# A change to a kernel

A Trainium2 kernel in raw Bass. Each change is traced through the code before it is run; then its result is given, and at the end why.

## The inputs

From the reference program:

~~~python
kernel_name = 'mk_metaformer_d1_conv_nchw512_d042e2'
~~~

The reference program's inputs, by name, type and shape:

~~~text
x: float32 [8, 512, 32, 32]
L0_conv_Wq: float32 [512, 512]
L0_conv_bq: float32 [512]
L0_conv_Wk: float32 [512, 512]
L0_conv_bk: float32 [512]
L0_conv_Wv: float32 [512, 512]
L0_conv_bv: float32 [512]
L0_conv_Wo: float32 [512, 512]
L0_conv_bo: float32 [512]
L0_ffn_gate_weight: float32 [512, 16]
L0_ffn_w1: float32 [16, 512, 512]
L0_ffn_b1: float32 [16, 512]
L0_ffn_w2: float32 [16, 512, 512]
L0_ffn_b2: float32 [16, 512]
~~~

## The kernel

This version passes the check below. Parts that the changes do not touch are left out, as marked.

~~~python
from contextlib import ExitStack
import concourse.bass as bass
from concourse import mybir
F32 = mybir.dt.float32
F32R = mybir.dt.float32r
U32 = mybir.dt.uint32
ACT = mybir.ActivationFunctionType
ALU = mybir.AluOpType
AX = mybir.AxisListType
P = 128
B, C, N = 8, 512, 1024
NT = N // P
KC = C // P
H, D = 8, 64
PAIRS = H // 2
E, FF = 16, 512
CAP = N // E * 2
EPS1, EPS2 = 1e-6, 1e-5
UP = 2 * NT
UNITS = PAIRS * UP
BLOCKS = UNITS // 2
QC = 2 * P
RING = NT + PAIRS * 4 + 2 * UNITS
def ring_norm(i):
    return i
def ring_proj(p, r):
    return NT + 4 * p + (2 * (UP * p - 2) if p else 0) + r
def ring_probs(u, c):
    return NT + 4 * min(PAIRS, (u + 2) // UP + 1) + 2 * u + c
def split_weights_dram(nc):
    wqk = nc.dram_tensor("wqk_split", [PAIRS, P, 4, KC, P], F32).ap()
    wv = nc.dram_tensor("wv_split", [P, 2, KC, C], F32).ap()
    return wqk, wv
EARLY_AT = [50, 52, 54, 55, 57, 59]
EARLY_BLOCK = [24, 25, 26, 26, 27, 28]
WRAP = [("norm", 0), ("root", 0), ("t", 4), ("norm", 1), ("n2", 0), ("t", 5), ("norm", 2), ("n2", 1),
# ... lines 37 to 39 left out
RES_TILES = {5: [6, 7], 26: [0, 1], 27: [2], 28: [3, 4], 29: [5]}
HEAD_UNITS = NT
HEAD_BLOCKS = NT // 2
NORMS = H - 1 + HEAD_BLOCKS
def attention(nc, x, wT, b_row, b_col, gate, out, n2_dram, aff_dram, ident):
    wqk_dram, wv_dram = split_weights_dram(nc)
    rinv_rows = nc.dram_tensor("rinv_rows", [H - 1, N], F32).ap()
    with ExitStack() as ctx:
        def sb(name, shape, dt=F32):
            return ctx.enter_context(nc.sbuf_tensor(name, shape, dt))
        def sem(name):
            return ctx.enter_context(nc.semaphore(name))
        wqk = sb("wqk", [P, 4, KC, P], F32R)
        wo = sb("wo", [P, 2, KC, C], F32R)
        xt = sb("xt", [P, NT, C])
        nT = sb("nT", [P, 2, KC, N], F32R)
# ... lines 56 to 58 left out
        V = sb("V", [P, NT, PAIRS, 4, D], F32R)
        prob = sb("prob", [P, 2, N])
        tok = prob[:, :, :].rearrange("p a (s c) -> p (a s) c", c=C)
        PT = sb("PT", [P, 2, 2, NT, QC], F32R)
        w0 = PT[:, 0, 0, :, :].rearrange("p t q -> p (t q)").rearrange(
            "p (w k c) -> p w k c", w=4, k=KC)
        wv = PT[:, :, 1, :, :].rearrange("p h t q -> p h (t q)").rearrange(
            "p h (k c) -> p h k c", k=KC)
        oT = sb("oT", [P, KC, N])
        spare = sb("spare", [P, 2, C])
        def res(i):
            return oT[:, i // 2, (i % 2) * C:(i % 2) * C + C] if i < 6 else spare[:, i - 6, :]
        affT = oT[0:E, KC - 1, :]
        Rs = sb("Rs", [P, N])
        oHL = sb("oHL", [P, 2, QC])
        oS2 = sb("oS2", [P, 2, QC])
        n2T = Rs[:, :].rearrange("p (a k t) -> p a k t", a=2, k=KC)
        bv_bc = sb("bv_bc", [P, C])
        bo_bc = sb("bo_bc", [P, C])
        bqk = sb("bqk", [P, 2, KC])
# ... lines 79 to 91 left out
        aff = sb("aff", [P, NT, E])
        gmax = sb("gmax", [P, NT])
        gsum = sb("gsum", [P, NT])
        grec = sb("grec", [P, NT])
        unused = sb("unused", [P, 1])
        S = ctx.enter_context(nc.psum_tensor("S", [P, 2, N], F32))
        ring = ctx.enter_context(nc.psum_tensor("ring", [P, 2, 512], F32))
        O = ctx.enter_context(nc.psum_tensor("O", [P, 2, 512], F32))
        S4 = S[:, :, :].rearrange("p a (h n) -> p (a h) n", h=2)
        wv_raw_in = sem("wv_raw_in")
        wqk_raw_in = sem("wqk_raw_in")
# ... lines 103 to 131 left out
        ring_lo = sem("ring_lo")
        v_filled = sem("v_filled")
        v_sum = sem("v_sum")
# ... lines 135 to 141 left out
        pv_done = sem("pv_done")
        o_copied = sem("o_copied")
# ... lines 144 to 162 left out
        def all_images(engine, image):
            for b in range(B):
                image(b, b == B - 1)
        EARLY = 2 * (PAIRS - 1)
        QB = NT // 2
        PIECES = EARLY + QB
        def piece(j):
            if j < EARLY:
                return j // 2, slice(j % 2 * 512, j % 2 * 512 + 512)
            return PAIRS - 1, slice((j - EARLY) * QC, (j - EARLY) * QC + QC)
        def norms_of_piece(j):
            return 2 * (j // 2) + 2 if j < EARLY else H - 1 + (j - EARLY) + 1
        def staged(j, h):
            if j == 0:
                return kd[:, h, :, :].rearrange("p l n -> p (l n)")
            return qs[:, :, :].rearrange("p a n -> p (a n)") if h == 0 else wqk[:, :, :, :].rearrange(
                "p w k c -> p (w k c)")
        def flat(ap):
            return ap.rearrange("p a n -> p (a n)")
# ... lines 182 to 187 left out
            def load_x(j):
                for i in range(2):
                    sp.dma_start(xt[:, 4 * i:4 * i + 4, :],
                                 x[j, :, :].rearrange("(i p) c -> p i c", p=P)[:, 4 * i:4 * i + 4, :]
                                 ).then_inc(x_in[i], 16)
            def load_pair(p):
                sp.dma_start(wqk[:, :, :, :].bitcast(F32), wqk_dram[p]).then_inc(wqk_in, 16)
            def load_first_pair():
                sp.dma_start(w0.bitcast(F32), wqk_dram[0]).then_inc(w0_in, 16)
            def duplicate_k(j, p):
                for r in range(2):
                    sp.wait_ge(ring_lo, j * RING + ring_proj(p, r) + 1)
                    cols = slice(r * 512, r * 512 + 512)
                    for odd in range(2):
                        rows, other = slice(D * odd, D * odd + D), slice(D * (1 - odd), D * (1 - odd) + D)
                        sp.dma_start(kd[other, odd, :, cols].bitcast(F32),
                                     kd[rows, odd, :, cols].bitcast(F32)).then_inc(k_dup, 16)
# ... lines 205 to 237 left out
                def load_residual(k):
                    if k == 3:
                        sp.dma_start(spare[:, :, :], src[:, 6:8, :]).then_inc(res_in[k], 16)
                        return
                    sp.wait_ge(os_lo, b * PIECES + 2 * k + 2)
                    sp.dma_start(dst[:, k, :, :], src[:, 2 * k:2 * k + 2, :]).then_inc(res_in[k], 16)
                def spread_inverse(h):
                    row, units = rinv_rows[h:h + 1, :], slice(HEAD_UNITS * h, HEAD_UNITS * h + HEAD_UNITS)
                    odd = h % 2
                    sp.wait_ge(rinv_done, b * NORMS + h + 1)
                    sp.dma_start(row.rearrange("a (p u) -> p (a u)", p=P), rinv[:, units]).then_inc(rinv_out, 16)
                    sp.wait_ge(rinv_out, b * (16 * (H - 1)) + 16 * h + 16)
                    if h >= 2:
                        sp.wait_ge(o_norm, b * NORMS + h - 1)
                    sp.dma_start(Rs[D * odd:D * odd + D, :], row.broadcast_to([D, N])).then_inc(Rs_in[odd], 16)
# ... lines 253 to 289 left out
            def low_of_v(j):
                for i in range(NT):
                    pool.wait_ge(v_hi, j * NT + i + 1)
                    src = tok[:, i % 4, :].rearrange("p (a h d) -> p a h d", a=PAIRS, h=2)
                    nc.gpsimd.tensor_tensor(V[:, i, :, 1:3, :], src,
                                            V[:, i, :, 0:4:3, :].bitcast(F32), ALU.subtract).then_inc(v_lo, 1)
# ... lines 296 to 299 left out
                def low_of_output(j):
                    chunk, cols = piece(j)
                    pool.wait_ge(o_norm, b * NORMS + norms_of_piece(j))
                    pool.wait_ge(os_hi, b * PIECES + j + 1)
                    nc.gpsimd.tensor_tensor(oS[:, 1, chunk, cols], oT[:, chunk, cols],
                                            oS[:, 0, chunk, cols].bitcast(F32), ALU.subtract).then_inc(os_lo, 1)
                def add_bo(i):
                    pool.wait_ge(res_in[i // 2], b * 16 + 16)
                    nc.gpsimd.tensor_tensor(res(i), res(i), bo_bc[:, :], ALU.add).then_inc(xbo, 1)
                def tiles_added(m):
                    return sum(len(v) for k, v in RES_TILES.items() if k <= m)
                def pieces_split(m):
                    return sum(k - 2 < m for k in EARLY_BLOCK) + max(0, m - (BLOCKS - QB))
                def norms_made(m):
                    return m // HEAD_BLOCKS if m <= BLOCKS - HEAD_BLOCKS else H - 1 + m - (BLOCKS - HEAD_BLOCKS)
# ... lines 315 to 357 left out
        def _(act):
            def root(n, count, tiles):
                act.wait_ge(ve_done[n], count + 1)
                nc.scalar.activation(std[:, n, tiles], ve[:, n, tiles], ACT.Sqrt).then_inc(std_done[n], 1)
            def high_of_norm(j, i):
                k = ring_norm(i)
                act.wait_ge(ring_filled, j * RING + k + 1)
                nc.scalar.activation(nT[:, 0, :, i * P:(i + 1) * P],
                                     ring[:, k % 2, :].rearrange("p (k t) -> p k t", k=KC),
                                     ACT.Copy).then_inc(ring_hi, 1)
            def high_of_v(j, i):
                act.wait_ge(v_sum, j * NT + i + 1)
                src = tok[:, i % 4, :].rearrange("p (a h d) -> p a h d", a=PAIRS, h=2)
                nc.scalar.activation(V[:, i, :, 0:4:3, :], src, ACT.Copy).then_inc(v_hi, 1)
            def high_of_proj(j, p, r0=0, r1=4):
                for r in range(r0, r1):
                    k = ring_proj(p, r)
                    act.wait_ge(ring_filled, j * RING + k + 1)
                    cols = slice((r % 2) * 512, (r % 2) * 512 + 512)
                    for odd in range(2):
                        rows = slice(D * odd, D * odd + D)
                        dst = kd[rows, odd, 0, cols] if r < 2 else qs[rows, odd, cols]
                        nc.scalar.activation(dst, ring[rows, k % 2, :], ACT.Identity,
                                             bias=bqk[rows, 1 - r // 2, p:p + 1]).then_inc(ring_hi if odd else even_hi, 1)
            def exponentials(j, s):
                act.wait_ge(max_done, j * UNITS + s + 1)
                nc.scalar.activation(prob[:, s % 2, :], S[:, s % 2, :], ACT.Exp, bias=nmax[:, s:s + 1],
                                     accum_out=rsum[:, s:s + 1]).then_inc(exp_done, 1)
            def high_of_probs(j, u):
                for c in range(2):
                    k = ring_probs(u, c)
                    act.wait_ge(ring_filled, j * RING + k + 1)
                    if u // 2 >= 2 and u % 2 == 0 and c == 0:
                        act.wait_ge(pv_done, j * BLOCKS + u // 2 - 1)
                    nc.scalar.activation(PT[:, 0, u // 2 % 2, 4 * c:4 * c + 4, u % 2 * P:u % 2 * P + P],
                                         ring[:, k % 2, :].rearrange("p (m q) -> p m q", m=4),
                                         ACT.Copy).then_inc(ring_hi, 1)
            def high_of_weights(w):
                raw, hi, _, scale = splits[w]
                nc.scalar.activation(hi, raw, ACT.Copy, scale=scale).then_inc(w_hi, 1)
            act.wait_ge(ones_set, 1)
            nc.scalar.activation(unused[:, :], ones[:, 0:1], ACT.Sqrt)
# ... lines 400 to 423 left out
            def image(b, last):
                def high_of_output(j):
                    chunk, cols = piece(j)
                    act.wait_ge(o_norm, b * NORMS + norms_of_piece(j))
                    nc.scalar.activation(oS[:, 0, chunk, cols], oT[:, chunk, cols], ACT.Copy).then_inc(os_hi, 1)
                def copy_output(m):
                    act.wait_ge(pv_done, b * BLOCKS + m + 1)
                    if m >= BLOCKS - HEAD_BLOCKS:
                        cols = slice(m % HEAD_BLOCKS * QC, m % HEAD_BLOCKS * QC + QC)
                        nc.scalar.activation(Rs[D:2 * D, cols], O[D:2 * D, m % 2, QC:2 * QC], ACT.Copy)
                    if m >= 2:
                        act.wait_ge(o_sum, b * BLOCKS + m - 1)
                    nc.scalar.activation(oHL[:, m % 2, :], O[:, m % 2, 0:QC], ACT.Copy).then_inc(o_copied, 1)
                for s in range(3, UNITS + 1):
                    act.wait_ge(ring_filled, b * RING + ring_probs(s - 3, 1) + 1)
                    exponentials(b, s - 1)
                    if s < UNITS and s % UP == 0:
                        high_of_proj(b, s // UP)
                    if s >= 8 and s % 2 == 0:
                        copy_output((s - 8) // 2)
                    high_of_probs(b, s - 2)
                    if s in EARLY_AT:
                        high_of_output(EARLY_AT.index(s))
                high_of_probs(b, UNITS - 1)
                high_of_output(EARLY)
                copy_output(BLOCKS - 3)
                if not last:
                    root(0, b + 1, slice(0, NT))
                copy_output(BLOCKS - 2)
                high_of_output(EARLY + 1)
                copy_output(BLOCKS - 1)
                high_of_output(EARLY + 2)
# ... lines 456 to 465 left out
                    high_of_proj(b + 1, 0, 0, 3)
                def copy_logits(h):
                    act.wait_ge(logits, b * 2 + h + 1)
                    nc.scalar.activation(affT[:, 512 * h:512 * h + 512], O[0:E, h, :], ACT.Copy
                                         ).then_inc(logits_copied, 1)
                for i in range(NT):
                    if i == 2 and not last:
                        high_of_proj(b + 1, 0, 3, 4)
                    act.wait_ge(n2_filled, b * NT + i + 1)
                    nc.scalar.activation(n2T[:, i % 2, :, :], S4[:, 2 + i % 2, :].rearrange("p (k t) -> p k t", k=KC),
                                         ACT.Copy).then_inc(n2_copied, 1)
                    if i == 6:
                        copy_logits(0)
# ... lines 479 to 486 left out
                    high_of_probs(b + 1, 0)
                for i in range(2):
                    act.wait_ge(affT_filled, b * 2 + i + 1)
                    nc.scalar.activation(affT[:, 512 * i:512 * i + 512], O[0:E, 1 - i, :], ACT.Copy
                                         ).then_inc(affT_copied, 1)
            all_images(act, image)
        @block.vector
        def _(dve):
            def low_of_weights(w):
                raw, hi, lo, scale = splits[w]
                dve.wait_ge(w_hi, w + 1)
                nc.vector.scalar_tensor_tensor(out=lo, in0=raw, scalar=scale, in1=hi.bitcast(F32),
                                               op0=ALU.mult, op1=ALU.subtract).then_inc(w_lo, 1)
            def statistics(n, j, i, src):
                nc.vector.bn_stats(stats[:, n, i, :], src).then_inc(stats_done[n], 1)
            def variance(n, count, tiles, done, eps):
                dve.wait_ge(stats_done[n], done)
                dve.sem_inc(dve_passed, 1)
                for i in range(tiles.start, tiles.stop):
                    last_mv = nc.vector.bn_aggr(mv[:, n, i, :], stats[:, n, i, :])
                last_mv.then_inc(mv_done[n], 1)
                dve.wait_ge(mv_done[n], count + 1)
                nc.vector.tensor_scalar(ve[:, n, tiles], mv[:, n, tiles, 1], eps, None, ALU.add
                                        ).then_inc(ve_done[n], 1)
            def inverse_root(n, count, tiles):
# ... lines 512 to 518 left out
                dve.wait_ge(newton[n], count * 5 + 3)
                nc.vector.tensor_scalar(c, out_r, -0.5, 1.5, ALU.mult, ALU.add).then_inc(newton[n], 1)
                dve.wait_ge(newton[n], count * 5 + 4)
                nc.vector.tensor_tensor(out_r, a, c, ALU.mult).then_inc(newton[n], 1)
                dve.wait_ge(newton[n], count * 5 + 5)
            def normalise(n, i, tile):
                nc.vector.tensor_scalar(tile, tile, mv[:, n, i, 0:1], rstd[:, n, i:i + 1],
                                        ALU.subtract, ALU.mult).then_inc(norm_done[n], 1)
            def low_of_norm(j, i):
                k = ring_norm(i)
                dve.wait_ge(ring_hi, j * RING + k + 1)
                nc.vector.tensor_tensor(nT[:, 1, :, i * P:(i + 1) * P],
                                        ring[:, k % 2, :].rearrange("p (k t) -> p k t", k=KC),
                                        nT[:, 0, :, i * P:(i + 1) * P].bitcast(F32),
                                        ALU.subtract).then_inc(ring_lo, 1)
            def sum_of_v(j, i):
                dve.wait_ge(v_filled, j * NT + i + 1)
                if i >= 4:
                    dve.wait_ge(v_lo, j * NT + i - 3)
                nc.vector.tensor_tensor(tok[:, i % 4, :], O[:, i % 2, :], bv_bc[:, :], ALU.add).then_inc(v_sum, 1)
            def low_of_proj(j, p, beside=None):
                for r in range(4):
                    if beside is not None:
                        beside(r)
                    k = ring_proj(p, r)
                    cols = slice((r % 2) * 512, (r % 2) * 512 + 512)
                    for odd in range(2):
                        if odd:
                            dve.wait_ge(ring_hi, j * RING + k + 1)
                        else:
                            dve.wait_ge(even_hi, j * (4 * PAIRS) + 4 * p + r + 1)
                        rows, other = slice(D * odd, D * odd + D), slice(D * (1 - odd), D * (1 - odd) + D)
                        hi, lo = ((kd[rows, odd, 0, cols], kd[rows, odd, 1, cols]) if r < 2 else
                                  (qs[rows, odd, cols], qs[other, odd, cols]))
                        last_lo = nc.vector.scalar_tensor_tensor(
                            out=lo, in0=ring[rows, k % 2, :], scalar=bqk[rows, 1 - r // 2, p:p + 1],
                            in1=hi.bitcast(F32), op0=ALU.add, op1=ALU.subtract)
                    last_lo.then_inc(ring_lo, 1)
            def maximum(j, s):
                dve.wait_ge(s_filled, j * UNITS + s + 1)
                nc.vector.tensor_reduce(nmax[:, s:s + 1], S[:, s % 2, :], AX.X, ALU.max, negate=True
                                        ).then_inc(max_done, 1)
# ... lines 561 to 584 left out
            def image(b, last):
                def tile_t(i):
                    dve.wait_ge(y_filled, b * NT + i + 1)
                    dve.wait_ge(xbo, b * NT + (2 if i >= 6 else i + 3))
                    nc.vector.tensor_tensor(res(i), S4[:, i % 4, :], res(i), ALU.add).then_inc(t_done, 1)
                    dve.wait_ge(t_done, b * NT + i + 1)
                    statistics(1, b, i, res(i))
                for s in range(2, UNITS + 2):
                    if s < UNITS and s % UP == 0:
                        p = s // UP
                        def next_statistics(r):
                            i = 4 * (p - 1) + r
                            if r == 0:
                                dve.wait_ge(x_in[p - 1], b * 16 + 32)
                            statistics(0, b + 1, i, xt[:, i, :])
# ... lines 600 to 605 left out
                    for c in range(2):
                        k = ring_probs(u, c)
                        here = (u // 2 % 2, slice(4 * c, 4 * c + 4), slice(u % 2 * P, u % 2 * P + P))
                        dve.wait_ge(ring_hi, b * RING + k + 1)
                        nc.vector.tensor_tensor(PT[:, 1, here[0], here[1], here[2]],
                                                ring[:, k % 2, :].rearrange("p (m q) -> p m q", m=4),
                                                PT[:, 0, here[0], here[1], here[2]].bitcast(F32),
                                                ALU.subtract).then_inc(ring_lo, 1)
                        if c == 0 and s < UNITS and s % UP == 0:
                            maximum(b, s)
                    group = HEAD_UNITS if u < UNITS - HEAD_UNITS else 2
                    if u % group == group - 1:
                        units = slice(u + 1 - group, u + 1)
                        dve.wait_ge(exp_done, b * UNITS + u + 1)
                        nc.vector.reciprocal(rinv[:, units], rsum[:, units]).then_inc(rinv_done, 1)
                if not last:
# ... lines 622 to 649 left out
                    maximum(b + 1, 0)
                    maximum(b + 1, 1)
                dve.wait_ge(logits_turned, b + 1)
                lgp = O[:, 0, 0:NT * E].rearrange("p (i e) -> p i e", e=E)
                nc.vector.tensor_reduce(gmax[:, :], lgp, AX.X, ALU.max).then_inc(soft, 1)
                dve.wait_ge(soft, b * 5 + 1)
                nc.vector.tensor_tensor(lg[:, :, :], lgp, gmax[:, :].unsqueeze(2).broadcast_to([P, NT, E]),
                                        ALU.subtract).then_inc(soft, 1)
                dve.wait_ge(soft_exp, b + 1)
                nc.vector.tensor_reduce(gsum[:, :], lg[:, :, :], AX.X, ALU.add).then_inc(soft, 1)
                dve.wait_ge(soft, b * 5 + 3)
                nc.vector.reciprocal(grec[:, :], gsum[:, :]).then_inc(soft, 1)
# ... lines 662 to 666 left out
        def _(pe):
            def products(dst, pairs):
                for n, (l, r) in enumerate(pairs):
                    last_mm = nc.tensor.matmul(dst, l, r, start=(n == 0), stop=(n == len(pairs) - 1))
                return last_mm
            HL = [(0, 0), (0, 1), (1, 0)]
            def turn_norm(j, i, first):
                k = ring_norm(i)
                pe.wait_ge(norm_done[0], j * NT + i + 1)
                if not first or i >= 2:
                    pe.wait_ge(ring_lo, j * RING + k - 1)
                for c in range(KC):
                    last_t = nc.tensor.transpose(ring[:, k % 2, c * P:(c + 1) * P], xt[:, i, c * P:(c + 1) * P], ident)
                last_t.then_inc(ring_filled, 1)
            def project_v(j, i):
                pe.wait_ge(ring_lo, j * RING + ring_norm(i) + 1)
                if i >= 2:
                    pe.wait_ge(v_sum, j * NT + i - 1)
                products(O[:, i % 2, :], [(nT[:, l, c, i * P:(i + 1) * P], wv[:, w, c, :])
                                          for c in range(KC) for l, w in HL]).then_inc(v_filled, 1)
            def project_pair(j, p, r0=0, r1=4):
                w = wqk if p else w0
                if r0 == 0:
                    if p:
                        pe.wait_ge(wqk_in, j * (16 * (PAIRS - 1)) + 16 * p)
                    else:
                        pe.wait_ge(w0_in, j * 16 + 16)
                for r in range(r0, r1):
                    k = ring_proj(p, r)
                    pe.wait_ge(ring_lo, j * RING + k - 1)
                    products(ring[:, k % 2, :],
                             [(w[:, 2 * (1 - r // 2) + h, c, :], nT[:, l, c, (r % 2) * 512:(r % 2) * 512 + 512])
                              for c in range(KC) for h, l in HL]).then_inc(ring_filled, 1)
            def scores(j, s):
                odd, i = s // NT % 2, s % NT
                if s % UP == 0:
                    pe.wait_ge(ring_lo, j * RING + ring_proj(s // UP, 2) + 1)
                    pe.wait_ge(k_dup, j * (64 * PAIRS) + 64 * (s // UP) + 64)
                if s % UP == QB:
                    pe.wait_ge(ring_lo, j * RING + ring_proj(s // UP, 3) + 1)
                if s >= 2:
                    pe.wait_ge(exp_done, j * UNITS + s - 1)
                for m in range(2):
                    for l in range(2):
                        last_mm = nc.tensor.matmul(S[:, s % 2, 512 * m:512 * m + 512], qs[:, odd, i * P:(i + 1) * P],
                                                   kd[:, odd, l, 512 * m:512 * m + 512],
                                                   start=(l == 0), stop=(l == 1))
                last_mm.then_inc(s_filled, 1)
            def turn_probs(j, u, c):
                k = ring_probs(u, c)
                pe.wait_ge(exp_done, j * UNITS + u + 1)
                pe.wait_ge(ring_lo, j * RING + k - 1)
                for m in range(4):
                    last_t = nc.tensor.transpose(ring[:, k % 2, m * P:(m + 1) * P],
                                                 prob[:, u % 2, (4 * c + m) * P:(4 * c + m + 1) * P], ident)
                last_t.then_inc(ring_filled, 1)
            for i in range(NT):
                turn_norm(0, i, True)
# ... lines 725 to 737 left out
            def image(b, last):
                def product_with_v(m, part):
                    head = m // QB
                    if part == 0:
                        if m == 0:
                            pe.wait_ge(v_lo, b * NT + NT)
                        if m >= 2:
                            pe.wait_ge(o_copied, b * BLOCKS + m - 1)
                        pe.wait_ge(ring_lo, b * RING + ring_probs(2 * m + 1, 1) + 1)
                    for t in range(2 * part, 2 * part + 2):
                        for l in range(2):
                            last_mm = nc.tensor.matmul(
                                O[:, m % 2, 0:QC],
                                V[:, t, head // 2, 2 * (head % 2):2 * (head % 2) + 2, :].rearrange("p h d -> p (h d)"),
                                PT[:, l, m % 2, t, :],
                                start=(t + l == 0), stop=(t == NT - 1 and l == 1))
                    if part == 3 and m < BLOCKS - HEAD_BLOCKS:
                        last_mm.then_inc(pv_done, 1)
                def inverse_sums(m):
                    if m < BLOCKS - HEAD_BLOCKS:
                        return
                    pe.wait_ge(rinv_done, b * NORMS + H - 1 + m - (BLOCKS - HEAD_BLOCKS) + 1)
                    for j in range(2):
                        last_t = nc.tensor.transpose(O[:, m % 2, QC + j * P:QC + (j + 1) * P],
                                                     rinv[:, 2 * m + j:2 * m + j + 1].broadcast_to([P, P]), ident)
                    last_t.then_inc(pv_done, 1)
                def turn_and_multiply(u, m, half):
                    for c in range(2):
                        if m >= 0:
                            product_with_v(m, 2 * half + c)
                        turn_probs(b, u, c)
                    if m >= 0 and half == 1:
                        inverse_sums(m)
                def project_out(i, part):
                    if part == 0:
                        pe.wait_ge(os_lo, b * PIECES + EARLY)
                        if i < 4:
                            pe.wait_ge(exp_done, b * UNITS + UNITS - 1 + i // 2)
                        else:
                            pe.wait_ge(t_done, b * NT + i - 3)
                    else:
                        pe.wait_ge(os_lo, b * PIECES + EARLY + i // 2 + 1)
                    for c in range(KC - 1) if part == 0 else [KC - 1]:
                        for n, (l, w) in enumerate(HL):
                            last_mm = nc.tensor.matmul(S4[:, i % 4, :], oS[:, l, c, i * P:(i + 1) * P], wo[:, w, c, :],
                                                       start=(c + n == 0), stop=(c == KC - 1 and n == 2))
                    if part == 1:
                        last_mm.then_inc(y_filled, 1)
                for s in range(3, UNITS):
                    m, half = (s - 5) // 2, (s - 5) % 2
# ... lines 788 to 827 left out
                def turn_n2(i):
                    pe.wait_ge(norm_done[1], b * NT + i + 1)
                    if i >= 2:
                        pe.wait_ge(n2_copied, b * NT + i - 1)
                    for c in range(KC):
                        last_t = nc.tensor.transpose(S4[:, 2 + i % 2, c * P:(c + 1) * P],
                                                     res(i)[:, c * P:(c + 1) * P], ident)
                    last_t.then_inc(n2_filled, 1)
                if not last:
                    project_pair(b + 1, 0, 0, 3)
# ... lines 838 to 840 left out
                if last:
                    pe.wait_ge(o_copied, b * BLOCKS + BLOCKS)
                else:
                    project_pair(b + 1, 0, 3, 4)
                    pe.wait_ge(v_sum, b * NT + 2 * NT)
                for i in range(NT):
                    pe.wait_ge(n2_copied, b * NT + i + 1)
                    last_mm = products(O[0:E, i // 4, i % 4 * P:i % 4 * P + P],
                                       [(gate_sb[:, c, :], n2T[:, i % 2, c, :]) for c in range(KC)])
                    if i % 4 == 3:
                        last_mm.then_inc(logits, 1)
                    if i < NT - 2:
                        turn_n2(i + 2)
# ... lines 854 to 857 left out
                pe.wait_ge(logits_copied, b * 2 + 2)
                pe.sem_inc(pe_passed, 1)
                for i in range(NT):
                    last_t = nc.tensor.transpose(O[:, 0, i * E:(i + 1) * E], affT[:, i * P:(i + 1) * P],
                                                 ident[0:E, 0:E])
                last_t.then_inc(logits_turned, 1)
                if not last:
                    turn_probs(b + 1, 0, 0)
                    turn_probs(b + 1, 0, 1)
                    scores(b + 1, 2)
                pe.wait_ge(soft, b * 5 + 5)
                for h in range(2):
                    for i in range(4):
                        last_t = nc.tensor.transpose(O[0:E, 1 - h, i * P:(i + 1) * P], aff[:, 4 * h + i, :], ident)
                    last_t.then_inc(affT_filled, 1)
            all_images(pe, image)
def program(nc, out, x, wT, b_row, b_col, gate, w1, w2, b1, b2):
    n2 = nc.dram_tensor("n2_rows", [B, N, C], F32).ap()
    aff = nc.dram_tensor("affinities", [B, E, N], F32).ap()
    with ExitStack() as ctx:
        ident = ctx.enter_context(nc.sbuf_tensor("ident", [P, P], F32))
        idx = ctx.enter_context(nc.sbuf_tensor("idx", [P, E * B], U32))
        gates = ctx.enter_context(nc.sbuf_tensor("gates", [P, E * B], F32))
        ident_made = ctx.enter_context(nc.semaphore("ident_made"))
        with nc.Block() as block:
            @block.gpsimd
            def _(pool):
                nc.gpsimd.memset(ident[:, :], 0.0).then_inc(ident_made, 1)
                pool.wait_ge(ident_made, 1)
                nc.gpsimd.affine_select(out=ident[:, :], in_=ident[:, :], compare_op=ALU.not_equal, fill=1.0,
                                        base=0, pattern=[[-1, P]], channel_multiplier=1).then_inc(ident_made, 1)
                pool.wait_ge(ident_made, 2)
        attention(nc, x, wT, b_row, b_col, gate, out, n2, aff, ident[:, :])
        experts(nc, aff, w1, w2, b1, b2, out.rearrange("b n c -> (b n) c"), n2.rearrange("b n c -> (b n) c"),
                ident[:, :], idx[:, :], gates[:, :])
def experts(nc, aff_dram, w1, w2, b1, b2, out_rows, n2_rows, ident, idx, gates):
    STEPS = CAP // 8
    G = 4
    COLS = G * CAP
    with ExitStack() as ctx:
        def sb(name, shape, dt=F32):
            return ctx.enter_context(nc.sbuf_tensor(name, shape, dt))
        def sem(name):
            return ctx.enter_context(nc.semaphore(name))
# ... lines 902 to 919 left out
        xr = ctx.enter_context(nc.psum_tensor("xr", [P, 2, 512], F32))
        p1 = ctx.enter_context(nc.psum_tensor("p1", [P, 2, 512], F32))
        p2 = ctx.enter_context(nc.psum_tensor("p2", [P, 4, 512], F32))
# ... lines 923 to 947 left out
        WCH = 2 * KC
        def every_expert(engine, expert):
            expert(0, 0, False)
            expert(1, 1, False)
            with engine.Fori(1, E // 2 - 1) as twos:
                expert(2 * twos, 0, False)
                expert(2 * twos + 1, 1, False)
            expert(E - 2, 0, False)
            expert(E - 1, 1, True)
        def started(e, g, n):
            return type(e) is not int or e > 0 or g > 0 or n >= 0
        @block.sync
        def _(sp):
            def load(e, k):
                sp.dma_start(wraw[:, 0:KC, :], w1[e]).then_inc(w_in, 16)
                sp.dma_start(wraw[:, KC:2 * KC, :], w2[e]).then_inc(w_in, 16)
                sp.dma_start(b1s[:, k, :], b1[e]).then_inc(b12_in[k], 16)
                sp.dma_start(b2s[:, k, :], b2[e].broadcast_to([P, C])).then_inc(b12_in[k], 16)
# ... lines 966 to 978 left out
            def columns(e, k):
                nc.gpsimd.tensor_copy(idxc[:, k, :], idx[:, bass.ds(e * B, B)])
                nc.gpsimd.tensor_copy(gatec[:, k, :], gates[:, bass.ds(e * B, B)]).then_inc(cols_made, 1)
            def gather(k, g):
                for j in range(G):
                    pool.indirect_dma_start(
                        out=xg[:, g, j, :], out_offset=None, in_=n2_rows,
                        in_offset=bass.IndirectOffsetOnAxis(ap=idxc[:, k, G * g + j:G * g + j + 1], axis=0),
                    ).then_inc(gathered[g], 16)
            def scatter(e, k, g):
                for j in range(G):
                    pool.wait_ge(y_done, e * (2 * G) + G * g + j + 1)
                    if type(e) is not int or e > 0:
                        pool.wait_ge(added[G * g + j], e * 16)
                    pool.sem_inc(pool_passed2, 1)
                    pool.indirect_dma_start(
                        out=out_rows, out_offset=bass.IndirectOffsetOnAxis(ap=idxc[:, k, G * g + j:G * g + j + 1], axis=0),
                        in_=y[:, g, j, :], in_offset=None, compute_op=ALU.add,
                    ).then_inc(added[G * g + j], 16)
# ... lines 998 to 1027 left out
            def turn(v, g, j):
                act.wait_ge(xr_filled, v * G + j + 1)
                nc.scalar.activation(xT[:, g, 0, :, j * P:(j + 1) * P],
                                     xr[:, j % 2, :].rearrange("p (k t) -> p k t", k=KC),
                                     ACT.Copy).then_inc(xr_hi, 1)
# ... lines 1033 to 1063 left out
            def split_chunk(e, k, c):
                if c == 0:
                    dve.wait_ge(w_in, e * 32 + 32)
                nc.vector.tensor_copy(ws[:, k, 0, c, :], wraw[:, c, :]).then_inc(ws_hi, 1)
                dve.wait_ge(ws_hi, e * WCH + c + 1)
                nc.vector.tensor_tensor(ws[:, k, 1, c, :], wraw[:, c, :], ws[:, k, 0, c, :].bitcast(F32),
                                        ALU.subtract).then_inc(ws_lo, 1)
            def turn(v, g, j):
                dve.wait_ge(xr_hi, v * G + j + 1)
                nc.vector.tensor_tensor(xT[:, g, 1, :, j * P:(j + 1) * P],
                                        xr[:, j % 2, :].rearrange("p (k t) -> p k t", k=KC),
                                        xT[:, g, 0, :, j * P:(j + 1) * P].bitcast(F32),
                                        ALU.subtract).then_inc(xr_lo, 1)
# ... lines 1077 to 1132 left out
        def _(pe):
            HL = [(0, 0), (0, 1), (1, 0)]
            def products(dst, pairs):
                for n, (l, r) in enumerate(pairs):
                    last = nc.tensor.matmul(dst, l, r, start=(n == 0), stop=(n == len(pairs) - 1))
                return last
            def turn(e, v, g, j):
                if j == 0:
                    pe.wait_ge(gathered[g], e * (16 * G) + 16 * G)
                if type(v) is not int or v > 0 or j >= 2:
                    pe.wait_ge(xr_lo, v * G + j - 1)
                for c in range(KC):
                    last = nc.tensor.transpose(xr[:, j % 2, c * P:(c + 1) * P], xg[:, g, j, c * P:(c + 1) * P],
                                               ident)
                last.then_inc(xr_filled, 1)
# ... lines 1148 to 1180 left out
_OUT = "out_dram"
def kernel(**inputs):
# ... lines 1183 to 1187 left out
    def chunks(w):
        return w.reshape(*w.shape[:-2], KC, P, w.shape[-1]).swapaxes(-3, -2)
# ... lines 1190 to 1202 left out
    d = {k: nc.dram_tensor(k, v.shape, F32, kind="ExternalInput").ap() for k, v in arrays.items()}
    out = nc.dram_tensor(_OUT, (B, N, C), F32, kind="ExternalOutput").ap()
# ... lines 1205 to 1208 left out
~~~

## The check

Each version is built for the chip and then run in the instruction-level simulator with its race detector on. The run must end, and the outputs must be finite and agree with the reference within bounds. A version can fail by a data race, a semaphore race, a deadlock, NaN or inf, wrong values, a read of memory that it has not written, or a refusal by the build. The simulator fills memory that was never written with NaN and refuses most reads of bytes that still belong to an earlier tile. The race detector takes semaphore waits and drains, with what follows from them, as order. Queue order serves between TensorE's matmuls and transposes, except in the row-tile case below; on another engine it does not order a compute instruction's write after an earlier compute instruction's read, whatever the distance. It also counts as data races, when nothing orders them, two engines on one PSUM bank and 32-partition quadrant, reads included; two matmuls from different row tiles of one tiling mode into one bank and quadrant; and two Pool instructions in which different Q7 cores both read or both write the same 16 partitions, the cores being counted from each operand's start partition. A wait on an engine's compute instruction covers its earlier compute instructions. Most reads of SBUF or PSUM bytes last written under another tensor's name are refused, padding included.

## Change 1, to the kernel above

~~~diff
--- before.py
+++ after.py
@@ -27,6 +27,17 @@
     return NT + 4 * p + (2 * (UP * p - 2) if p else 0) + r
 def ring_probs(u, c):
     return NT + 4 * min(PAIRS, (u + 2) // UP + 1) + 2 * u + c
+def ring_slots():
+    narrow = ring_probs(3, 0), ring_probs(UNITS - 8, 0)
+    slots, used, last_use = [], {}, []
+    for k in range(2 * RING):
+        i = k % RING
+        slot = (i - narrow[0]) % 3 if narrow[0] <= i < narrow[1] else i % 2
+        slots.append(slot)
+        last_use.append(used.get(slot, k) - RING)
+        used[slot] = k
+    return slots[RING:], last_use[RING:]
+SLOT, LAST_USE = ring_slots()
 def split_weights_dram(nc):
     wqk = nc.dram_tensor("wqk_split", [PAIRS, P, 4, KC, P], F32).ap()
     wv = nc.dram_tensor("wv_split", [P, 2, KC, C], F32).ap()
@@ -95,8 +106,10 @@
         grec = sb("grec", [P, NT])
         unused = sb("unused", [P, 1])
         S = ctx.enter_context(nc.psum_tensor("S", [P, 2, N], F32))
-        ring = ctx.enter_context(nc.psum_tensor("ring", [P, 2, 512], F32))
-        O = ctx.enter_context(nc.psum_tensor("O", [P, 2, 512], F32))
+        ring = ctx.enter_context(nc.psum_tensor("ring", [P, 3, 512], F32))
+        O = ctx.enter_context(nc.psum_tensor("O", [P, 2, QC], F32))
+        def wide(i):
+            return O[:, :, :].rearrange("p a q -> p (a q)") if i == 0 else ring[:, 2, :]
         S4 = S[:, :, :].rearrange("p a (h n) -> p (a h) n", h=2)
         wv_raw_in = sem("wv_raw_in")
         wqk_raw_in = sem("wqk_raw_in")
@@ -363,7 +376,7 @@
                 k = ring_norm(i)
                 act.wait_ge(ring_filled, j * RING + k + 1)
                 nc.scalar.activation(nT[:, 0, :, i * P:(i + 1) * P],
-                                     ring[:, k % 2, :].rearrange("p (k t) -> p k t", k=KC),
+                                     ring[:, SLOT[k], :].rearrange("p (k t) -> p k t", k=KC),
                                      ACT.Copy).then_inc(ring_hi, 1)
             def high_of_v(j, i):
                 act.wait_ge(v_sum, j * NT + i + 1)
@@ -377,7 +390,7 @@
                     for odd in range(2):
                         rows = slice(D * odd, D * odd + D)
                         dst = kd[rows, odd, 0, cols] if r < 2 else qs[rows, odd, cols]
-                        nc.scalar.activation(dst, ring[rows, k % 2, :], ACT.Identity,
+                        nc.scalar.activation(dst, ring[rows, SLOT[k], :], ACT.Identity,
                                              bias=bqk[rows, 1 - r // 2, p:p + 1]).then_inc(ring_hi if odd else even_hi, 1)
             def exponentials(j, s):
                 act.wait_ge(max_done, j * UNITS + s + 1)
@@ -390,7 +403,7 @@
                     if u // 2 >= 2 and u % 2 == 0 and c == 0:
                         act.wait_ge(pv_done, j * BLOCKS + u // 2 - 1)
                     nc.scalar.activation(PT[:, 0, u // 2 % 2, 4 * c:4 * c + 4, u % 2 * P:u % 2 * P + P],
-                                         ring[:, k % 2, :].rearrange("p (m q) -> p m q", m=4),
+                                         ring[:, SLOT[k], :].rearrange("p (m q) -> p m q", m=4),
                                          ACT.Copy).then_inc(ring_hi, 1)
             def high_of_weights(w):
                 raw, hi, _, scale = splits[w]
@@ -430,10 +443,10 @@
                     act.wait_ge(pv_done, b * BLOCKS + m + 1)
                     if m >= BLOCKS - HEAD_BLOCKS:
                         cols = slice(m % HEAD_BLOCKS * QC, m % HEAD_BLOCKS * QC + QC)
-                        nc.scalar.activation(Rs[D:2 * D, cols], O[D:2 * D, m % 2, QC:2 * QC], ACT.Copy)
+                        nc.scalar.activation(Rs[D:2 * D, cols], ring[D:2 * D, 2, m % 2 * QC:m % 2 * QC + QC], ACT.Copy)
                     if m >= 2:
                         act.wait_ge(o_sum, b * BLOCKS + m - 1)
-                    nc.scalar.activation(oHL[:, m % 2, :], O[:, m % 2, 0:QC], ACT.Copy).then_inc(o_copied, 1)
+                    nc.scalar.activation(oHL[:, m % 2, :], O[:, m % 2, :], ACT.Copy).then_inc(o_copied, 1)
                 for s in range(3, UNITS + 1):
                     act.wait_ge(ring_filled, b * RING + ring_probs(s - 3, 1) + 1)
                     exponentials(b, s - 1)
@@ -466,7 +479,7 @@
                     high_of_proj(b + 1, 0, 0, 3)
                 def copy_logits(h):
                     act.wait_ge(logits, b * 2 + h + 1)
-                    nc.scalar.activation(affT[:, 512 * h:512 * h + 512], O[0:E, h, :], ACT.Copy
+                    nc.scalar.activation(affT[:, 512 * h:512 * h + 512], wide(h)[0:E, :], ACT.Copy
                                          ).then_inc(logits_copied, 1)
                 for i in range(NT):
                     if i == 2 and not last:
@@ -487,7 +500,7 @@
                     high_of_probs(b + 1, 0)
                 for i in range(2):
                     act.wait_ge(affT_filled, b * 2 + i + 1)
-                    nc.scalar.activation(affT[:, 512 * i:512 * i + 512], O[0:E, 1 - i, :], ACT.Copy
+                    nc.scalar.activation(affT[:, 512 * i:512 * i + 512], wide(1 - i)[0:E, :], ACT.Copy
                                          ).then_inc(affT_copied, 1)
             all_images(act, image)
         @block.vector
@@ -528,14 +541,14 @@
                 k = ring_norm(i)
                 dve.wait_ge(ring_hi, j * RING + k + 1)
                 nc.vector.tensor_tensor(nT[:, 1, :, i * P:(i + 1) * P],
-                                        ring[:, k % 2, :].rearrange("p (k t) -> p k t", k=KC),
+                                        ring[:, SLOT[k], :].rearrange("p (k t) -> p k t", k=KC),
                                         nT[:, 0, :, i * P:(i + 1) * P].bitcast(F32),
                                         ALU.subtract).then_inc(ring_lo, 1)
             def sum_of_v(j, i):
                 dve.wait_ge(v_filled, j * NT + i + 1)
                 if i >= 4:
                     dve.wait_ge(v_lo, j * NT + i - 3)
-                nc.vector.tensor_tensor(tok[:, i % 4, :], O[:, i % 2, :], bv_bc[:, :], ALU.add).then_inc(v_sum, 1)
+                nc.vector.tensor_tensor(tok[:, i % 4, :], wide(i % 2), bv_bc[:, :], ALU.add).then_inc(v_sum, 1)
             def low_of_proj(j, p, beside=None):
                 for r in range(4):
                     if beside is not None:
@@ -551,7 +564,7 @@
                         hi, lo = ((kd[rows, odd, 0, cols], kd[rows, odd, 1, cols]) if r < 2 else
                                   (qs[rows, odd, cols], qs[other, odd, cols]))
                         last_lo = nc.vector.scalar_tensor_tensor(
-                            out=lo, in0=ring[rows, k % 2, :], scalar=bqk[rows, 1 - r // 2, p:p + 1],
+                            out=lo, in0=ring[rows, SLOT[k], :], scalar=bqk[rows, 1 - r // 2, p:p + 1],
                             in1=hi.bitcast(F32), op0=ALU.add, op1=ALU.subtract)
                     last_lo.then_inc(ring_lo, 1)
             def maximum(j, s):
@@ -608,7 +621,7 @@
                         here = (u // 2 % 2, slice(4 * c, 4 * c + 4), slice(u % 2 * P, u % 2 * P + P))
                         dve.wait_ge(ring_hi, b * RING + k + 1)
                         nc.vector.tensor_tensor(PT[:, 1, here[0], here[1], here[2]],
-                                                ring[:, k % 2, :].rearrange("p (m q) -> p m q", m=4),
+                                                ring[:, SLOT[k], :].rearrange("p (m q) -> p m q", m=4),
                                                 PT[:, 0, here[0], here[1], here[2]].bitcast(F32),
                                                 ALU.subtract).then_inc(ring_lo, 1)
                         if c == 0 and s < UNITS and s % UP == 0:
@@ -650,7 +663,7 @@
                     maximum(b + 1, 0)
                     maximum(b + 1, 1)
                 dve.wait_ge(logits_turned, b + 1)
-                lgp = O[:, 0, 0:NT * E].rearrange("p (i e) -> p i e", e=E)
+                lgp = wide(0)[:, 0:NT * E].rearrange("p (i e) -> p i e", e=E)
                 nc.vector.tensor_reduce(gmax[:, :], lgp, AX.X, ALU.max).then_inc(soft, 1)
                 dve.wait_ge(soft, b * 5 + 1)
                 nc.vector.tensor_tensor(lg[:, :, :], lgp, gmax[:, :].unsqueeze(2).broadcast_to([P, NT, E]),
@@ -674,15 +687,15 @@
                 k = ring_norm(i)
                 pe.wait_ge(norm_done[0], j * NT + i + 1)
                 if not first or i >= 2:
-                    pe.wait_ge(ring_lo, j * RING + k - 1)
+                    pe.wait_ge(ring_lo, j * RING + LAST_USE[k] + 1)
                 for c in range(KC):
-                    last_t = nc.tensor.transpose(ring[:, k % 2, c * P:(c + 1) * P], xt[:, i, c * P:(c + 1) * P], ident)
+                    last_t = nc.tensor.transpose(ring[:, SLOT[k], c * P:(c + 1) * P], xt[:, i, c * P:(c + 1) * P], ident)
                 last_t.then_inc(ring_filled, 1)
             def project_v(j, i):
                 pe.wait_ge(ring_lo, j * RING + ring_norm(i) + 1)
                 if i >= 2:
                     pe.wait_ge(v_sum, j * NT + i - 1)
-                products(O[:, i % 2, :], [(nT[:, l, c, i * P:(i + 1) * P], wv[:, w, c, :])
+                products(wide(i % 2), [(nT[:, l, c, i * P:(i + 1) * P], wv[:, w, c, :])
                                           for c in range(KC) for l, w in HL]).then_inc(v_filled, 1)
             def project_pair(j, p, r0=0, r1=4):
                 w = wqk if p else w0
@@ -693,8 +706,9 @@
                         pe.wait_ge(w0_in, j * 16 + 16)
                 for r in range(r0, r1):
                     k = ring_proj(p, r)
-                    pe.wait_ge(ring_lo, j * RING + k - 1)
-                    products(ring[:, k % 2, :],
+                    if j * RING + LAST_USE[k] >= 0:
+                        pe.wait_ge(ring_lo, j * RING + LAST_USE[k] + 1)
+                    products(ring[:, SLOT[k], :],
                              [(w[:, 2 * (1 - r // 2) + h, c, :], nT[:, l, c, (r % 2) * 512:(r % 2) * 512 + 512])
                               for c in range(KC) for h, l in HL]).then_inc(ring_filled, 1)
             def scores(j, s):
@@ -715,9 +729,10 @@
             def turn_probs(j, u, c):
                 k = ring_probs(u, c)
                 pe.wait_ge(exp_done, j * UNITS + u + 1)
-                pe.wait_ge(ring_lo, j * RING + k - 1)
+                if j * RING + LAST_USE[k] >= 0:
+                    pe.wait_ge(ring_lo, j * RING + LAST_USE[k] + 1)
                 for m in range(4):
-                    last_t = nc.tensor.transpose(ring[:, k % 2, m * P:(m + 1) * P],
+                    last_t = nc.tensor.transpose(ring[:, SLOT[k], m * P:(m + 1) * P],
                                                  prob[:, u % 2, (4 * c + m) * P:(4 * c + m + 1) * P], ident)
                 last_t.then_inc(ring_filled, 1)
             for i in range(NT):
@@ -747,7 +762,7 @@
                     for t in range(2 * part, 2 * part + 2):
                         for l in range(2):
                             last_mm = nc.tensor.matmul(
-                                O[:, m % 2, 0:QC],
+                                O[:, m % 2, :],
                                 V[:, t, head // 2, 2 * (head % 2):2 * (head % 2) + 2, :].rearrange("p h d -> p (h d)"),
                                 PT[:, l, m % 2, t, :],
                                 start=(t + l == 0), stop=(t == NT - 1 and l == 1))
@@ -758,7 +773,7 @@
                         return
                     pe.wait_ge(rinv_done, b * NORMS + H - 1 + m - (BLOCKS - HEAD_BLOCKS) + 1)
                     for j in range(2):
-                        last_t = nc.tensor.transpose(O[:, m % 2, QC + j * P:QC + (j + 1) * P],
+                        last_t = nc.tensor.transpose(ring[:, 2, m % 2 * QC + j * P:m % 2 * QC + (j + 1) * P],
                                                      rinv[:, 2 * m + j:2 * m + j + 1].broadcast_to([P, P]), ident)
                     last_t.then_inc(pv_done, 1)
                 def turn_and_multiply(u, m, half):
@@ -845,7 +860,7 @@
                     pe.wait_ge(v_sum, b * NT + 2 * NT)
                 for i in range(NT):
                     pe.wait_ge(n2_copied, b * NT + i + 1)
-                    last_mm = products(O[0:E, i // 4, i % 4 * P:i % 4 * P + P],
+                    last_mm = products(wide(i // 4)[0:E, i % 4 * P:i % 4 * P + P],
                                        [(gate_sb[:, c, :], n2T[:, i % 2, c, :]) for c in range(KC)])
                     if i % 4 == 3:
                         last_mm.then_inc(logits, 1)
@@ -858,7 +873,7 @@
                 pe.wait_ge(logits_copied, b * 2 + 2)
                 pe.sem_inc(pe_passed, 1)
                 for i in range(NT):
-                    last_t = nc.tensor.transpose(O[:, 0, i * E:(i + 1) * E], affT[:, i * P:(i + 1) * P],
+                    last_t = nc.tensor.transpose(wide(0)[:, i * E:(i + 1) * E], affT[:, i * P:(i + 1) * P],
                                                  ident[0:E, 0:E])
                 last_t.then_inc(logits_turned, 1)
                 if not last:
@@ -868,7 +883,7 @@
                 pe.wait_ge(soft, b * 5 + 5)
                 for h in range(2):
                     for i in range(4):
-                        last_t = nc.tensor.transpose(O[0:E, 1 - h, i * P:(i + 1) * P], aff[:, 4 * h + i, :], ident)
+                        last_t = nc.tensor.transpose(wide(1 - h)[0:E, i * P:(i + 1) * P], aff[:, 4 * h + i, :], ident)
                     last_t.then_inc(affT_filled, 1)
             all_images(pe, image)
 def program(nc, out, x, wT, b_row, b_col, gate, w1, w2, b1, b2):
~~~

### Trace

1. Hunks in order.
 - `ring_slots` builds `SLOT` and `LAST_USE` from two passes over RING indices.
 - `ring` grows to three banks. `O` shrinks to `[P, 2, QC]`. `wide(0)` is all of `O`; `wide(1)` is `ring[:, 2, :]`.
 - ACT: `high_of_norm`, `high_of_proj` and `high_of_probs` read `ring[:, SLOT[k], :]`. `copy_output` takes inverse sums from ring bank 2 and values from `O[:, m % 2, :]`. The logits and affinity copies use `wide`.
 - DVE: `low_of_norm`, `low_of_proj` and the lowering of the probabilities in the s loop use SLOT; `sum_of_v` and the softmax input use `wide`.
 - PE: `turn_norm`, `project_pair` and `turn_probs` use SLOT and wait on LAST_USE. `project_v`, the logits and the turns use `wide`. `product_with_v` writes `O[:, m % 2, :]`, and `inverse_sums` writes ring bank 2.
 - No semaphore is added or removed.

2. PSUM space. S is 2*1024*4 = 8 KiB, four banks. `ring` is 3*512*4 = 6 KiB, three banks. `O` is 2*256*4 = 2 KiB, one bank. The total is eight banks, as many as there are. The important fact is that both halves of `O` now lie in one bank; before, `m % 2` chose between two banks.

3. The slot table. NT=8, PAIRS=4, UP=16, UNITS=64, BLOCKS=32, RING=8+16+128=152. `ring_probs(3,0)` = 8+4+6 = 18. `ring_probs(56,0)` = 8+16+112 = 136. Indices 18 to 135 cycle over three banks; the rest alternate over two. Index 18 takes slot 0, last used by 16; 19 takes slot 1, last used by 17. Index 20 takes slot 2, last used by 134 of the image before, so LAST_USE is 134-152 = -18, and for j=0 the guard skips the wait. Middle: 60 takes slot 0, last used by 57, so PE waits for `ring_lo` 58. Each bank is refilled only after the DVE read of its last use, and that read follows the ACT read through `ring_hi`.

4. Does the return to two slots deadlock? Index 135 has (135-18)%3 = 0 and 136 has 136%2 = 0, so `turn_probs(56, 0)` waits for `ring_lo` 136, the lowering of `ring_probs(55,1)`. ACT performs `high_of_probs(55)` at s=57, after waiting for `ring_probs(54,1)` and making exponentials 56. Neither needs index 136, so the chain drains. Index 137 (slot 1) last follows 133. At the image boundary, index 0 of the next image follows 150, which gives the same threshold as the old k-1.

5. Who else uses ring bank 2? `project_v` writes it for odd i, and `sum_of_v` reads it with `v_sum` ordering the next write. Affinity turns with h=0 write it, and ACT reads it. The next image's first slot-2 fill is index 20, `turn_probs(3,1)`: ring_probs(4,0) is 20, so the fill is really `turn_probs(4,0)`. It waits for `exp_done` of unit 4, an ACT instruction issued in the s loop after the affinity copies, and a wait on an engine's compute instruction covers its earlier compute instructions. That reuse is ordered.

6. First reuse of `O` by products. `product_with_v(0, 0)` waits for `v_lo` of all eight tiles, which follow `v_hi` and `v_sum`, so the DVE reads of `wide(0)` are over. For a later image, its `ring_lo` wait on `ring_probs(1,1)` follows ACT's `high_of_probs(1)`, after the affinity copies. Closed.

7. Can PE write one half of `O` while ACT reads the other? The wait in `product_with_v` is `pe.wait_ge(o_copied, b * BLOCKS + m - 1)`, under `if m >= 2`. It covers copies 0 to m-2. That protects the same half, from block m-2, but not the copy of block m-1, which now reads the same bank.

8. Another ordering might cover it. Take b=0, m=1. On PE, `m, half = (s - 5) // 2, (s - 5) % 2` puts parts 0 and 1 of block 1 at s=7 and parts 2 and 3 at s=8. On ACT, `copy_output((s - 8) // 2)` puts copy 0 at s=8. Copy 0 waits for `pv_done` 1, which the last matmul of block 0 increments at PE's s=6. PE's block 1 has no `o_copied` wait at all. Its other wait is `ring_lo` for `ring_probs(3,1)`, and that needs ACT's `high_of_probs(3)` at s=5, before copy 0. So nothing in `product_with_v(1, 0)` waits for copy 0.

9. The turns in between: the body of PE's s loop is left out, but `high_of_probs(b, s - 2)` and the wait on `ring_probs(s - 3, 1)` in ACT fit units u=s-2 being turned at s. For s=8, `turn_probs(6, 0)` needs exponentials of unit 6, which ACT makes at s=7, and the lowered index three back, so ACT work of unit 4 at s=6. All precede copy 0 on ACT, so they do not force PE to follow it. `scores(8)` would need `exp_done` of unit 6, also earlier.

10. The reverse direction: is copy 0 forced after all of block 1? ACT at s=8 waits for `ring_probs(5,1)`, turned at PE's s=7, and then for the maximum of unit 7. These can place parts 0 and 1 before the copy, but not parts 2 and 3 of s=8. So those matmuls and copy 0 are unordered both ways: PE writes columns 256 to 511 of the bank while ACT reads columns 0 to 255 over all 128 partitions.

11. The Trainium skill's PSUM page states that a TensorE write and a ScalarE read of one bank and 32-partition quadrant collide even at disjoint columns. A general block repeats the pattern: for m=10, the `o_copied` threshold is 9, copies 0 to 8, while copy 9 sits at ACT's s=26 beside PE's parts 2 and 3 of block 10 at s=26.

12. Would the shared bank also damage sums? `start` clears the bits of the whole bank, but block m-1 has already issued its last matmul when block m starts, and clearing bits leaves data. Values are not the first worry. At the tail, `inverse_sums(m)` writes one half of ring bank 2 while ACT may copy the other half for `Rs`, a second hazard of the same kind.

13. Weighing: the slot table, guards and reuse of `wide` close. The failure expected first is the bank conflict between `product_with_v(1)` and `copy_output(0)`, present in every image, since the `o_copied` distance of two blocks was kept while two banks became one. The left-out PE loop lines could save it by a further wait on copies, which no printed line suggests and which two-bank code had no need of. The forecast is a data race.

Verdict before the run: it fails with a data race (chance of passing: 5 in 100).

### Result

The version failed with a data race.

~~~text
PsumBankConflict: PSUM bank conflict (core 0): Activation READ(O) and the earlier PE WRITE(O) both use PSUM bank 7, partitions 0-31, and nothing orders them: the earlier instruction is PE instruction #296 and engine Activation is only synchronized with PE instructions through #280.
Prior Instruction I-14725 :  PE Matmult out=[dt.float32@O_set+256:[[512, 128], [1, 256]]] in=[dt.float32r@PT_set+7936:[[8192, 128], [1, 256]], dt.float32r@V_set+7168:[[8192, 128], [1, 128]]] start_tensor_calc=False stop_tensor_calc=True tile_size=(128, 128) tile_position=(0, 0)  update:S[pv_done]++1
Current Instruction I-3613 : ACT Activation wait:S[pv_done]>=1 out=[dt.float32@oHL_set:[[512, 128], [1, 256]]] in=[dt.float32@O_set:[[512, 128], [1, 256]], 0, 1, 0] func=ActivationFunctionType.Copy  update:S[o_copied]++1
~~~

## Trying a fix

Steps 7, 8 and 10 found it. ACT's wait `S[pv_done]>=1` is `copy_output(0)`, reading `O_set`; PE's write `O_set+256`, with `PT_set+7936` (l=1, odd block, t=7), is block 1's last matmul. PE must await copy m-1, so copies must precede the turns behind that wait.

~~~diff
--- before.py
+++ after.py
@@ -453,12 +453,12 @@
                     if s < UNITS and s % UP == 0:
                         high_of_proj(b, s // UP)
-                    if s >= 8 and s % 2 == 0:
-                        copy_output((s - 8) // 2)
+                    if s >= 7 and s % 2 == 1:
+                        copy_output((s - 7) // 2)
                     high_of_probs(b, s - 2)
                     if s in EARLY_AT:
                         high_of_output(EARLY_AT.index(s))
+                copy_output(BLOCKS - 3)
                 high_of_probs(b, UNITS - 1)
                 high_of_output(EARLY)
-                copy_output(BLOCKS - 3)
                 if not last:
                     root(0, b + 1, slice(0, NT))
@@ -757,6 +757,6 @@
                         if m == 0:
                             pe.wait_ge(v_lo, b * NT + NT)
-                        if m >= 2:
-                            pe.wait_ge(o_copied, b * BLOCKS + m - 1)
+                        if m >= 1:
+                            pe.wait_ge(o_copied, b * BLOCKS + m)
                         pe.wait_ge(ring_lo, b * RING + ring_probs(2 * m + 1, 1) + 1)
                     for t in range(2 * part, 2 * part + 2):
~~~

Block m then starts after copy m-1, and copy m after block m, so `O` has one user at a time. The same wait covers the `Rs` copies from ring bank 2. The loop still makes copies 0 to 28. The risk is deadlock: the earlier copies wait on `o_sum`, and the PE tail and the SP and Pool orders are left out. The printed ACT order leaves room, so a pass is more likely. Chance of passing: 77 in 100.

The patched version passed the check.

The run confirms that order on `o_copied`, with `copy_output` one step earlier, gives no reported race or deadlock; the patched version was not run on a chip. The patch cures the fault. It gives up the overlap of block m's products with copy m-1, and keeps the three-bank ring. No run tested the two moves of `copy_output` alone; their need, and the forecast's view of the PE tail, rest on left-out lines.

## Why change 1 failed

The check counts PSUM users by bank and 32-partition quadrant, so disjoint columns do not help. In the passing kernel `O` was `[P, 2, 512]`: `m % 2` chose a 2 KiB bank for each block, so the wait for copy m-2 was enough.

The hazard is real on the chip if the two accesses overlap in time: the Trainium skill's PSUM page says that a TensorE write beside a ScalarE read of one bank and quadrant raises `PSUM_COLLISION`, and that colliding reads mostly return wrong data.

The trace in hindsight. The forecast was right. Steps 7, 8 and 10 decided it, and they hold. Step 5's "index 20, `turn_probs(3,1)`" is set right in its own sentence: that call is index 19, and 20 is `turn_probs(4,0)`.

Step 9 rests on the left-out PE loop body, as it says; the result shows no wait there that saves the pair.

Step 12's second hazard, `inverse_sums` beside the other half's copy for `Rs`, was never reported by itself. The patched version closes it with the same wait: `inverse_sums(m)` follows `product_with_v(m, 0)` on PE, which now waits for copy m-1, and ACT issues the `Rs` copy of block m-1 before that copy.

To carry over. When double-buffered PSUM halves are packed into one 2 KiB bank, recheck every reuse wait by bank and quadrant: a distance of two blocks that guarded separate banks can leave the neighbouring half's read unordered with the next write, unless another wait orders them.
